# A change to a kernel

A Trainium2 kernel in raw Bass for eight cores. Each change is traced through the code before it is run; then its result is given, and at the end why.

## The inputs

From the reference program:

~~~python
kernel_name = 'mk_adj_preln_d4_adj_r2_ec4d1a'
~~~

The reference program's inputs, by name, type and shape, before any split over the cores:

~~~text
x: float32 [8, 1024, 128]
adj: int32 [8, 1024, 1024]
nodemask: float32 [8, 1024]
L0_gnn_weight: float32 [3, 128, 128]
L0_gnn_w_ih: float32 [384, 128]
L0_gnn_w_hh: float32 [384, 128]
L0_gnn_b_ih: float32 [384]
L0_gnn_b_hh: float32 [384]
L1_gnn_Wq: float32 [128, 128]
L1_gnn_Wk: float32 [128, 128]
L1_gnn_Wv: float32 [128, 128]
L1_gnn_Wo: float32 [128, 128]
L1_gnn_bo: float32 [128]
L2_gnn_W: float32 [128, 128]
L2_gnn_a: float32 [256, 1]
L3_gnn_W: float32 [128, 128]
L3_gnn_a: float32 [256, 1]
~~~

## The kernel

This version passes the check below. Parts that the changes do not touch are left out, as marked.

~~~python
from contextlib import ExitStack
from itertools import zip_longest
import concourse.bass as bass
from concourse import mybir
F32, BF16, F16, I32 = mybir.dt.float32, mybir.dt.bfloat16, mybir.dt.float16, mybir.dt.int32
ACT = mybir.ActivationFunctionType
ALU = mybir.AluOpType
P = 128
G, N, D = 8, 1024, 128
T = N // P
HALF = N // 2
TH = T // 2
LAYERS = 3
HEADS, HD = 8, 16
PAIRS = HEADS // 2
SLOT = 32
# ... lines 17 to 19 left out
ROWS = HD * len(Q_BLOCKS)
TOPS = 2
GROUP = P // 2
REST = HD * 2 * (PAIRS - 1)
TOP_UNIT = 64.0
LOW_TOP = -float(2 ** 21)
UNITS = 2 * PAIRS
ROW_BANKS, SCORE_BANKS = 3, 4
LAG = T // 2
UNIT_STEPS = T * PAIRS + LAG
AHEAD = 6
# ... lines 31 to 33 left out
LOWEST = -3.0e38
LOW_F2 = -float(2 ** 70)
YBUFS, GBUFS = 8, 4
STEPS = 2 * T
RELUS_AHEAD = 4
# ... lines 39 to 47 stand in the diff
STAGES = T
H_SCALE = float(2 ** 12)
PROBS = 16
OW = 132
GRU_COLS = {"ident": P, "wih_t": 3 * D, "w0_t": LAYERS * D, "whh_t": 3 * D, "bih": 3, "bhh": 3}
LATE_COLS = {"gat_wt": 2 * D, "gat_a": 4, "gat_arep": 4 * P, "wq": P + REST, "wk": P + REST, "wv": D, "wo": D,
# ... lines 54 to 59 left out
def build(nc, x, adj, adj_t, nodemask, gru_pack, late_pack, gat_w, out):
    with ExitStack() as ctx:
# ... lines 62 to 65 left out
        gru_s = sb("gru_s", [P, sum(GRU_COLS.values())])
        late_s = sb("late_s", [P, sum(LATE_COLS.values())])
        ident_s, wih_s, w0t_s, whh_s, bih_s, bhh_s = columns_of(gru_s, GRU_COLS)
        w0t_s = w0t_s.rearrange("p (l d) -> p l d", l=LAYERS)
        gwt_s, ga_s, garep_s, wq_s, wk_s, wv_s, wo_s, wo_last_s, bo_s, slotsum_s, rowparts_s = columns_of(late_s, LATE_COLS)
# ... lines 71 to 73 left out
        wo_last_s = wo_last_s.rearrange("p (b d) -> p b d", b=2)
# ... lines 75 to 79 left out
        identb_s = sb("identb_s", [P, P], BF16)
        minus_s = sb("minus_s", [PARTS, P], BF16)
        alone_col = sb("alone_col", [P, T], BF16)
# ... lines 83 to 109 left out
        xs = sb("xs", [P, T, D])
# ... lines 111 to 123 left out
        vp = sb("vp", [P, T, HEADS, SLOT])
        rowmax = sb("rowmax", [P, 2, PAIRS, 2 * T])
# ... lines 126 to 128 left out
        pvs = stage[:, 2:4, :].rearrange("p a (b n) -> p (a b) n", b=2).bitcast(F32)
        rl = stage[:, 4, 0:HALF].bitcast(F32)
        first_hi = stage[:, 5, :].bitcast(F16).rearrange("p (i n) -> p i n", i=4)
        rcp = sb("rcp", [P, 4 * TH])
        ctxn = stage[:, 0:2, :].rearrange("p a (b n) -> p (a b) n", b=2).bitcast(F32)
# ... lines 134 to 138 left out
        psum = ctx.enter_context(nc.psum_tensor("banks", [P, 8, HALF], F32))
        halves = (slice(0, HALF), slice(HALF, N))
        quarters = (slice(0, HALF // 2), slice(HALF // 2, HALF))
# ... lines 142 to 146 left out
        result = ctxn[:, 0:2, :].rearrange("p a n -> p (a n)")
        aggT, rT, zT, tT, nT, wT, zhT = (workn[:, k, :] for k in range(1, 8))
        hs = workn[:, 5, :]
        ctx_all = xn[:, :, :].rearrange("p t d -> p (t d)")
        squares = q_rows[:, PAIRS - 1, 0:4 * (P + REST)].bitcast(F32).rearrange("p (k c) -> p k c", k=2)
# ... lines 152 to 154 left out
        gy, gp = work[:, 0:YBUFS, :], work[:, YBUFS:YBUFS + GBUFS, :]
        gup, gexp = work[:, 12:14, :], work[:, 14:16, :]
        gw_sum = k_rows[:, 2:4, :].bitcast(F32)
        bank_a, bank_b = ((0, 1), (2, 3)), ((2, 3), (0, 1))
# ... lines 159 to 165 stand in the diff
        def last_in_bank(u):
            return max((m for m in BANK_STEPS if m < u and score_bank(m) == score_bank(u)), default=None)
        def less_top_bank(k, half):
            return (wh_banks[k][2], f2_bank[0])[half]
        def sums(k, half):
            b = (bank_b, bank_a)[half][k][0]
# ... lines 172 to 178 left out
        names = ("chain var_ready rstd_ready norm_ready turned hT_ready "
                 "hs_ready hnat_ready hi_ready lo_ready agg_ready aggT_ready hn_ready r_ready "
                 "n_ready z_ready rT_ready zT_ready wT_ready t_ready nT_ready h_ready back_ready "
                 "rowsq_ready sumsq_psum sumsq_saved bounded grow_ready product_ready shrink_ready weights_grown units_in "
                 "first_ready first_hi_ready rows0_ready proj_ready part1_ready rest_ready part2_ready rows_in maxpart_ready maxrow_ready rowmax_done "
                 "later_low later_rows hsum_ready crossed_in lone_psum lone_ready vsum_psum vsum_saved vsum_cut vsum_in "
# ... lines 185 to 191 stand in the diff
        max_in = [sem(f"max_in{u}") for u in range(UNITS)]
        def row_uses(unit):
            hp, half = divmod(unit, 2)
            return [("row", unit, hp, half * TH + i, a, h) for i in range(TH) for a in range(2) for h in range(2)]
        lead_uses = row_uses(0) + [("max", 0)] + row_uses(1)[:AHEAD]
        step_uses = row_uses(1)[AHEAD:]
        for unit in range(2, UNITS):
            rows = row_uses(unit)
# ... lines 200 to 206 stand in the diff
        def score_at(n):
            return ROW_BANKS + n % SCORE_BANKS
        def streams(step):
            at = [(half, *divmod(step - half * LAG, T)) for half in range(2)]
            return [(half, hp, kt) for half, hp, kt in at if step >= half * LAG and hp < PAIRS]
        jobs = [(step, half, hp, kt, a) for step in range(UNIT_STEPS) for a in (0, 1) for half, hp, kt in streams(step)]
        first_job = [sum(1 for j in jobs if j[0] < step) for step in range(UNIT_STEPS + 1)]
        def unit_ends(step):
            return [2 * hp + half for half, hp, kt in streams(step) if kt == T - 1]
# ... lines 216 to 222 left out
        def rows_of(eng, keys, part):
            blocks, src, dst = ((Q_BLOCKS, qp, q_rows), (K_BLOCKS, kp, k_rows))[keys]
            eng.wait_ge(S[("part1_ready", "part2_ready")[part]], 2 * (keys + 1))
            for n, p in enumerate(blocks):
                if p == part:
                    for a in range(2):
                        eng.dma_start(dst[a * GROUP + n * HD:a * GROUP + (n + 1) * HD, 1:PAIRS, :],
                                      src[a * REST // 2:(a + 1) * REST // 2, part, :]).then_inc(S["rows_in"], 16)
        @block.sync
        def _(sp):
            sp.dma_start(xs[:, :, :], x).then_inc(x_in, 16)
# ... lines 234 to 243 left out
            sp.dma_start(mask_s[:, :], nodemask).then_inc(S["mask_in"], 16)
# ... lines 245 to 249 left out
            for a in range(2):
                for hp in range(1, PAIRS):
                    sp.dma_start(k_rows[a * GROUP + ROWS:a * GROUP + ROWS + TOPS, hp, :], top_units[:, :]).then_inc(S["units_in"], 16)
            def contexts(hp):
                sp.wait_ge(S["divided"], hp + 1)
                for j in range(4):
                    row = (2 * hp + j % 2) * HD
                    sp.dma_start(ctx_all[row:row + HD, halves[j // 2]], ctxn[SLOT * j:SLOT * j + HD, hp, :]).then_inc(S["ctx_in"], 16)
# ... lines 258 to 274 left out
            for h in range(2):
                sp.wait_ge(S["result_ready"], h + 1)
# ... lines 277 to 280 left out
        def _(pool):
# ... lines 282 to 288 left out
            pool.memset(qp[:, 0, 0:HALF], 1.0).then_inc(filled_s, 1)
# ... lines 290 to 317 left out
            pool.tensor_scalar(product[:], grow[:, 0:1], grow[:, 1:2], HD ** 0.5, ALU.mult, ALU.mult).then_inc(S["product_ready"], 1)
# ... lines 319 to 345 left out
        def _(dve):
            v = nc.vector
            links = [0]
            def link(ins):
                links[0] += 1
                ins.then_inc(S["chain"], 1)
                dve.wait_ge(S["chain"], links[0])
# ... lines 353 to 362 left out
            def normalise_steps(h, summed=False):
                ts = range(h * TH, (h + 1) * TH)
                c = slice(h * TH, (h + 1) * TH)
                mark, before = chain()
                if not summed:
                    for t in ts:
                        last = v.bn_stats(stats[:, t, :], xs[:, t, :])
                    mark(last)
                    yield
                    before()
                for t in ts:
                    last = v.bn_aggr(mv[:, t, :], stats[:, t, :])
                mark(last)
                yield
                before()
                v.tensor_scalar(var[:, c], mv[:, c, 1], EPS, None, ALU.add).then_inc(S["var_ready"], 1)
                norms[0] += 1
                n = norms[0]
                yield
                dve.wait_ge(S["rstd_ready"], n)
                for t in ts:
                    v.tensor_scalar(xn[:, t, :], xs[:, t, :], mv[:, t, 0:1], rstd[:, t:t + 1],
                                    ALU.subtract, ALU.mult).then_inc(S["norm_ready"], 1)
            def normalise(*hs, summed=False):
                for _ in zip_longest(*(normalise_steps(h, summed) for h in hs)):
                    pass
            def flat(tiles, h):
                return tiles[:, h * TH:(h + 1) * TH, :].rearrange("p t d -> p (t d)")
            dve.wait_ge(x_in, 16)
            normalise(0, 1)
            for h in range(2):
                dve.wait_ge(S["norm_ready"], TH * (h + 1))
                v.tensor_scalar(hs[:, halves[h]], flat(xn, h), 0.0, H_SCALE, ALU.max, ALU.mult).then_inc(S["hs_ready"], 1)
            dve.wait_ge(gru_in, 16 * len(gru_loads))
            v.tensor_tensor(brz_s[:], bih_s[:], bhh_s[:], ALU.add).then_inc(consts_ready, 1)
            dve.wait_ge(consts_ready, 1)
            v.tensor_scalar(nbz_s[:], brz_s[:, 1:2], -1.0, None, ALU.mult).then_inc(consts_ready, 1)
# ... lines 400 to 412 left out
            v.tensor_copy(identb_s[:], ident_s[:]).then_inc(consts_ready, 1)
            v.tensor_copy(identh_s[:], ident_s[:]).then_inc(consts_ready, 1)
            v.tensor_scalar(minus_ident[:], ident_s[:], -1.0, None, ALU.mult).then_inc(consts_ready, 1)
            for l in range(LAYERS):
                for h in range(2):
                    c = halves[h]
                    if l:
                        dve.wait_ge(S["hi_ready"], 2 * l + h + 1)
                        v.scalar_tensor_tensor(out=h_lo[:, c], in0=psum[:, h, :], scalar=H_SCALE, in1=h_hi[:, c],
                                               op0=ALU.mult, op1=ALU.subtract).then_inc(S["lo_ready"], 1)
                if l == 1:
# ... lines 424 to 428 left out
                    v.tensor_scalar(minus_lows[:], ident_s[:], qmask_s, None, ALU.mult).then_inc(consts_ready, 1)
                for h in range(2):
# ... lines 431 to 436 left out
                    v.tensor_tensor(tT[:, c], psum[:, 2 + h, :], tT[:, c], ALU.add).then_inc(S["t_ready"], 1)
# ... lines 438 to 441 left out
                    link(v.tensor_tensor(tT[:, c], nT[:, c], wT[:, c], ALU.mult))
                    v.tensor_tensor(hT[:, c], tT[:, c], zhT[:, c], ALU.add).then_inc(S["h_ready"], 1)
            for h in range(2):
                dve.wait_ge(S["back_ready"], h + 1)
                link(v.tensor_tensor(flat(xs, h), psum[:, h, :], flat(xs, h), ALU.add))
            normalise(0, 1)
            for i, (keys, h, bank) in enumerate(FIRST_ROWS):
                dve.wait_ge(S["first_hi_ready"], i + 1)
                v.scalar_tensor_tensor(out=(q_rows, k_rows)[keys][:, 0, halves[h]], in0=first_hi[:, i, :], scalar=(qmask_s, kmask_s)[keys],
                                       in1=psum[:, bank, :], op0=ALU.mult, op1=ALU.add).then_inc(S["rows0_ready"], 1)
            for t in range(T):
                dve.wait_ge(stage_used[t], 1)
            def empty(use):
                n, kind = slot_at[use], use[0]
                bank = slot_bank(n)
                dve.wait_ge(S["slot_ready"], n + 1)
                if kind == "row":
                    _, unit, hp, t, a, h = use
                    if n >= 2:
                        dve.wait_ge(S["slot_free"], n - 1)
                    v.tensor_tensor_reduce(junk[:, n % 2, 0:HALF], psum[:, bank, :], noedge[:, t, halves[h]], 1.0, LOWEST,
                                           ALU.add, ALU.max, rowmax[:, h, hp, a * T + t:a * T + t + 1]
                                           ).then_inc(S["slot_free"], 1)
                elif kind == "max":
                    unit = use[1]
                    if unit >= 2:
                        dve.wait_ge(max_in[unit - 2], 16 * 2)
                    v.tensor_copy(maxrow[:, unit % 2, :], psum[0:2 * TOPS * TH, bank, :].bitcast(F16)[:, 0:P]
                                  ).then_inc(S["slot_free"], 1)
                    dve.wait_ge(S["slot_free"], n + 1)
                    dve.sem_inc(S["maxrow_ready"], 1)
                elif kind == "sum":
                    hp = use[1]
                    if hp:
                        dve.wait_ge(S["slot_free"], slot_at[("sum", hp - 1)] + 1)
                    link(v.reciprocal(rl[:], psum[:, bank, :]))
# ... lines 478 to 505 stand in the diff
                tops = [rowmax[:, h, hp, :].rearrange("p (a t) -> p a t", a=2)[:, :, half * TH:(half + 1) * TH] for h in range(2)]
                rest = maxrest[:, unit % 2, :].rearrange("p (a t) -> p a t", a=2)
                parts = maxpart[:, unit % 2, :].rearrange("p (a c t) -> p a c t", a=2, c=TOPS)
                dve.wait_ge(S["slot_free"], slot_at[("row", unit, hp, half * TH + TH - 1, 1, 1)] + 1)
                link(v.scalar_tensor_tensor(out=rest, in0=tops[0], scalar=LOW_TOP, in1=tops[1], op0=ALU.max, op1=ALU.max))
                link(v.tensor_scalar(parts[:, :, 0, :], rest, 1.0 / TOP_UNIT, None, ALU.mult))
# ... lines 512 to 518 stand in the diff
                    v.reciprocal(shrink[:], product[:]).then_inc(S["shrink_ready"], 1)
                empty(use)
                if use[0] == "row" and use[1] >= 1 and use[3:] == ((use[1] % 2) * TH + TH - 1, 1, 1):
                    cut_maxima(use[1])
            dve.wait_ge(S["slot_free"], slot_at[("row", 1, 0, T - 1, 1, 1)] + 1)
            link(v.tensor_tensor(gm[:], rowmax[:, 0, 0, 0:T], rowmax[:, 1, 0, 0:T], ALU.max))
# ... lines 525 to 532 stand in the diff
                half_maxima[0] += 1
                if n >= 2:
                    dve.wait_ge(S["rowmax_done"], n - 1)
                v.tensor_tensor_reduce(junk[:, n % 2, 0:HALF], psum[:, f2_bank[h], :], noedge[:, t, halves[h]], 1.0, LOW_F2,
                                       ALU.add, ALU.max, mf2h[:, h, t:t + 1]).then_inc(S["rowmax_done"], 1)
            for k in range(2):
                def row_maxima(t):
                    for h in range(2):
                        half_maximum(t, h)
                def maxima(half):
                    c = slice(half * TH, (half + 1) * TH)
                    part = [top_parts[:, c, p] for p in range(PARTS)]
                    dve.wait_ge(S["rowmax_done"], 2 * T * k + (FIRSTS[k] + TH, 2 * T)[half])
                    link(v.tensor_tensor(mf2[:, c], mf2h[:, 0, c], mf2h[:, 1, c], ALU.max))
                    dve.wait_ge(S["fcol_saved"], WH_BANKS * (k + 1))
                    v.tensor_scalar(gm[:, c], mf2[:, c], SLOPE, None, ALU.mult).then_inc(S["small"], 1)
                    link(v.scalar_tensor_tensor(out=gx[:, c], in0=mf2[:, c], scalar=1.0 - SLOPE, in1=fcol[:, c, 0],
                                                op0=ALU.mult, op1=ALU.add))
                    dve.wait_ge(S["small"], 2 * k + half + 1)
                    link(v.scalar_tensor_tensor(out=gx[:, c], in0=gx[:, c], scalar=0.0, in1=gm[:, c], op0=ALU.max, op1=ALU.add))
                    link(v.tensor_copy(part[0], gx[:, c]))
                    link(v.tensor_tensor(gx[:, c], gx[:, c], part[0], ALU.subtract))
                    link(v.tensor_copy(part[1], gx[:, c]))
                    v.tensor_tensor(part[2], gx[:, c], part[1], ALU.subtract).then_inc(S["top_ready"], 1)
                def exponent(u):
                    y = gy[:, u % YBUFS, :]
                    if u in ROW_STEPS:
                        dve.wait_ge(S["wsum_ready"], k * len(ROW_STEPS) + ROW_STEPS.index(u) + 1)
                        dve.wait_ge(S["rowrelu_ready"], k * len(ROW_STEPS) + ROW_STEPS.index(u) + 1)
                        v.tensor_tensor(y, gw_sum[:, ROW_STEPS.index(u) % 2, :], y, ALU.add).then_inc(S["arg_ready"], 1)
# ... lines 563 to 565 left out
                    v.scalar_tensor_tensor(out=y, in0=psum[:, score_bank(u), :], scalar=fcol[:, u % T, 2:3], in1=y,
                                           op0=ALU.add, op1=ALU.add).then_inc(S["arg_ready"], 1)
                def masked_row(u):
# ... lines 569 to 572 left out
                    v.scalar_tensor_tensor(out=gw_sum[:, ROW_STEPS.index(u) % 2, :], in0=noedge_t[:, t, halves[half]],
                                           scalar=fcol[:, t, 2:3], in1=psum[:, less_top_bank(k, half), :],
                                           op0=ALU.add, op1=ALU.add).then_inc(S["wsum_ready"], 1)
                def epilogue_steps(half):
                    c = slice(half * TH, (half + 1) * TH)
                    o = sums(k, half)
                    mark, before = chain()
                    dve.wait_ge(S["gpv_step"], k * STEPS + (half + 1) * T)
                    mark(v.reciprocal(rinv[:, c].rearrange("p (b t) -> p b t", b=2), o[:, :, :, D]))
                    yield
                    before()
                    if k == 0:
                        dve.wait_ge(S["mask_in"], 16)
                        mark(v.tensor_tensor(rinv[:, c], rinv[:, c], mask_s[:, c], ALU.mult))
                        yield
                        before()
                    for b in range(2):
                        last = v.tensor_tensor(gup[:, half, b * 2 * D:(b + 1) * 2 * D].rearrange("p (t d) -> p t d", t=2),
                                               o[:, b, :, 0:D], rinv[:, half * TH + 2 * b:half * TH + 2 * b + 2, None].to_broadcast([P, 2, D]),
                                               ALU.mult)
                    last.then_inc(S["gout_ready"], 1)
                    yield
                    dve.wait_ge(S["gout_ready"], 2 * k + half + 1)
                    x_h = flat(xs, half)
                    if k == 0:
                        dve.wait_ge(S["less_one"], half + 1)
                        mark(v.scalar_tensor_tensor(out=x_h, in0=gup[:, half, :], scalar=0.0, in1=x_h, op0=ALU.max, op1=ALU.add))
                        yield
                        before()
                        dve.wait_ge(S["elu_out"], half + 1)
                        mark(v.scalar_tensor_tensor(out=x_h, in0=gexp[:, half, :], scalar=1.0, in1=x_h, op0=ALU.min, op1=ALU.add))
                        yield
                        before()
# ... lines 606 to 615 stand in the diff
                maxima(0)
                for h in range(FIRSTS[k] - TH, 2):
                    half_maximum(TH, h)
                first_half = epilogue_steps(0)
                for u in range(STEPS):
# ... lines 621 to 625 left out
                    elif u == 4:
                        maxima(1)
                    elif u == T + 4:
                        for _ in range(3 if k == 0 else 2):
                            next(first_half, None)
                    elif u in (T + 5, T + 6):
                        next(first_half, None)
                for _ in first_half:
                    pass
                next_norm = normalise_steps(0) if k == 0 else iter(())
                for _ in range(NORM_FIRST):
                    next(next_norm, None)
# ... lines 638 to 653 stand in the diff
            def turn_in(k, banks=(0, 1), hs=(0, 1)):
                for h in hs:
                    act.wait_ge(S["turned"], 2 * k + h + 1)
                    a.activation(hT[:, h * HALF:(h + 1) * HALF], psum[:, banks[h], :], ACT.Relu).then_inc(S["hT_ready"], 1)
# ... lines 658 to 660 left out
            turn_in(0)
# ... lines 662 to 684 left out
            for k in range(2):
                a.activation(warep_s[:, k, 0, :], psum[:, 6 + k, 0:P], ACT.Copy, scale=1.0 - SLOPE).then_inc(S["gfold_ready"], 1)
                a.copy(warep_s[:, k, 1, :], psum[:, 6 + k, P:2 * P]).then_inc(S["gfold_ready"], 1)
                a.activation(gw_s[:, k, D:D + 2], psum[:, 6 + k, 2 * P:2 * P + 2], ACT.Copy, scale=1.0 - SLOPE
                             ).then_inc(S["gfold_ready"], 1)
                a.activation(gw_s[:, k, D + 2:D + 3], psum[:, 6 + k, 2 * P + 1:2 * P + 2], ACT.Copy, scale=SLOPE
                             ).then_inc(S["gfold_ready"], 1)
# ... lines 692 to 722 left out
            for h in range(2):
                a.activation(workn[:, h, 0:HALF], hT[:, halves[h]], ACT.Copy, accum_out=hsum[:, h:h + 1]).then_inc(S["hsum_ready"], 1)
# ... lines 725 to 729 left out
            def save(unit):
                hp, half = divmod(unit, 2)
                rows = slice(half * GROUP, (half + 1) * GROUP)
                act.wait_ge(S["pv_done"], hp * T + half * LAG + T)
                a.copy(pvs[rows, hp, :], psum[rows, 7, :]).then_inc(S["pair_saved"], 1)
            a.activation(exp_first[:], nbz_s[:], ACT.Exp)
            act.wait_ge(S["shrink_ready"], 1)
            for n, (step, half, hp, kt, _) in enumerate(jobs):
                if step >= 2 and n == first_job[step]:
                    for unit in unit_ends(step - 2):
                        save(unit)
                act.wait_ge(S["score_ready"], n + 1)
                if n >= PROBS:
# ... lines 743 to 748 stand in the diff
                def projected(b):
                    tiles = slice(b * PER_BANK, min((b + 1) * PER_BANK, T))
                    n = tiles.stop - tiles.start
                    return tiles, psum[:, wh_banks[k][b], 0:n * WEXT].rearrange("p (t c) -> p t c", c=WEXT)
# ... lines 753 to 765 left out
                    a.activation(gy[:, u % YBUFS, :], f1row[:, halves[u // T]], ACT.Relu, bias=fcol[:, u % T, 1:2]
                                 ).then_inc(S["relu_ready"], 1)
                def top_rows(half):
                    act.wait_ge(S["top_psum"], 2 * k + half + 1)
# ... lines 770 to 776 stand in the diff
                        f1_row(h)
                else:
                    f1_row(0)
                    columns(0)
                    states(0)
                    turn_in(3, bank_a[1], (1,))
# ... lines 783 to 796 left out
                for u in range(STEPS):
                    act.wait_ge(S["arg_ready"], k * STEPS + u + 1)
                    if u >= GBUFS:
                        act.wait_ge(S["gpv_step"], k * STEPS + u - GBUFS + 1)
# ... lines 801 to 805 left out
                    if k == 0 and u == T + 5:
                        act.wait_ge(S["gout_ready"], 1)
                        a.activation(gexp[:, 0, :], gup[:, 0, :], ACT.Exp).then_inc(S["elu_out"], 1)
                if k == 0:
                    turn_in(3, bank_a[1], (0,))
                    act.wait_ge(S["gout_ready"], 2)
                    a.activation(gexp[:, 1, :], gup[:, 1, :], ACT.Exp).then_inc(S["elu_out"], 1)
        @block.tensor
        def _(pe):
            mm = nc.tensor.matmul
            def keep_warm(n, bank, source=edge01[:, 0, :]):
                for _ in range(n):
                    mm(psum[:, bank, :], source[:, 0:P], source[:, 0:HALF], start=True, stop=True)
            def turn_out(k, banks=(0, 1), hs=(0, 1)):
                for h in hs:
                    for t in range(TH):
                        pe.wait_ge(S["norm_ready"], k * T + h * TH + t + 1)
                        last = nc.tensor.transpose(psum[:, banks[h], t * P:(t + 1) * P], xn[:, h * TH + t, :], ident_s[:])
                    last.then_inc(S["turned"], 1)
# ... lines 825 to 852 left out
            def input_gates(l, h):
                c = halves[h]
                pe.wait_ge(S["lo_ready"], 2 * l + h + 1)
                mm(psum[:, h, :], whh_s[:, 2 * D:3 * D], hT[:, c], start=True, stop=True).then_inc(S["hn_ready"], 1)
                pe.wait_ge(S["aggT_ready"], 2 * l + h + 1)
                mm(psum[:, 4 + h, :], wfold_s[:, l, 0:D], aggT[:, c], start=False, stop=True).then_inc(S["r_ready"], 1)
                mm(psum[:, 2 + h, :], wfold_s[:, l, 2 * D:3 * D], aggT[:, c], start=True, stop=True).then_inc(S["n_ready"], 1)
                mm(psum[:, 6 + h, :], wfold_s[:, l, D:2 * D], aggT[:, c], start=False, stop=True).then_inc(S["z_ready"], 1)
# ... lines 861 to 883 left out
            mm(psum[:, 4, 0:2], ones_s[:], rowsq[:], start=True, stop=True).then_inc(S["sumsq_psum"], 1)
            def lone_rows(h):
                for t in range(T):
                    pe.wait_ge(noedge_t_ready, t + 1)
                    last = mm(psum[0:PARTS, 5 - h, :], ones_b[:], noedge_t[:, t, halves[h]], start=(t == 0), stop=(t == T - 1))
# ... lines 889 to 894 left out
            for k in range(2):
                mm(psum[:, 6 + k, 0:2 * P], gwt_s[:, k, :], garep_s[:, k, :, :].rearrange("p c n -> p (c n)"), start=True, stop=True)
                last = mm(psum[:, 6 + k, 2 * P:2 * P + 2], gwt_s[:, k, :], ga_s[:, k, :], start=True, stop=True)
# ... lines 898 to 900 left out
            keep_warm(WARM_QKV, 2)
            turn_out(1)
            def slots_free(n):
                before = [m for m in range(n) if slot_bank(m) == slot_bank(n)]
                if before:
                    pe.wait_ge(S["slot_free"], before[-1] + 1)
            def row_product(use):
                _, unit, hp, t, a, h = use
                rows = slice(a * GROUP, a * GROUP + ROWS)
                return mm(psum[:, slot_bank(slot_at[use]), :], q_rows[rows, hp, t * P:(t + 1) * P],
                          k_rows[rows, hp, halves[h]], start=True, stop=True)
            def fill(use):
                n, kind = slot_at[use], use[0]
                bank = slot_bank(n)
                slots_free(n)
                if kind == "row":
                    last = row_product(use)
                elif kind == "max":
                    pe.wait_ge(S["maxpart_ready"], use[1] + 1)
                    last = nc.tensor.transpose(psum[0:2 * TOPS * TH, bank, :].bitcast(F16)[:, 0:P],
                                               maxpart[:, use[1] % 2, :], identh_s[:])
                elif kind == "sum":
# ... lines 923 to 957 stand in the diff
                              wv_s[:], start=True, stop=True)
                last.then_inc(S["v_psum"], 1)
            def mask(n):
                _, half, hp, kt, a = jobs[n]
                if n >= SCORE_BANKS:
                    pe.wait_ge(S["prob_ready"], n - SCORE_BANKS + 1)
                for r in range(2):
                    rows, cols = slice(r * GROUP, (r + 1) * GROUP), slice((r ^ half) * GROUP, ((r ^ half) + 1) * GROUP)
                    edges = (noedge_t[rows, kt, halves[0]], crossed[rows, kt, :])[half]
                    mm(psum[cols, score_at(n), :], identb_s[rows, rows], edges, start=True, stop=False, skip_group_check=True)
            def score(n):
                _, half, hp, kt, a = jobs[n]
                rows = slice(a * GROUP, a * GROUP + ROWS + TOPS)
                mm(psum[:, score_at(n), :], k_rows[rows, hp, kt * P:(kt + 1) * P], q_rows[rows, hp, halves[half]],
                   start=False, stop=True, skip_group_check=True).then_inc(S["score_ready"], 1)
            def context(step):
                pe.wait_ge(S["prob_ready"], first_job[step + 1])
                if step == 0:
                    pe.wait_ge(S["vsum_in"], 16)
                ns = range(first_job[step], first_job[step + 1])
                for n in ns:
                    _, half, hp, kt, a = jobs[n]
                    if kt == 0:
                        if hp:
                            pe.wait_ge(S["pair_saved"], 2 * hp + half - 1)
                        j = 2 * half + a
                        mm(psum[SLOT * j:SLOT * (j + 1), 7, :], vsum_rows[:, 2 * hp + a, :], lone[:, halves[half]],
                           start=True, stop=False, skip_group_check=True)
                for n in ns:
                    _, half, hp, kt, a = jobs[n]
                    j = 2 * half + a
                    last = mm(psum[SLOT * j:SLOT * (j + 1), 7, :], vp[:, kt, 2 * hp + a, :], work[:, n % PROBS, :],
                              start=False, stop=(kt == T - 1), skip_group_check=True)
                last.then_inc(S["pv_done"], 1)
            pe.wait_ge(S["weights_grown"], 2)
            for i, (keys, h, bank) in enumerate(FIRST_ROWS):
                pe.wait_ge(S["hT_ready"], 2 + h + 1)
                mm(psum[:, bank, :], w_rows[keys][:, 0:P], hT[:, halves[h]], start=True, stop=True).then_inc(S["first_ready"], 1)
            pe.wait_ge(S["lone_ready"], 2)
            pe.wait_ge(S["gfold_ready"], 2 * 4)
# ... lines 998 to 1008 left out
            def project_rest(keys, h):
                if keys:
                    pe.wait_ge(S["v_ready"], 1)
                mm(psum[0:REST, rest_bank[keys][h], :], w_rows[keys][:, P:P + REST], hT[:, halves[h]], start=True, stop=False,
                   skip_group_check=True).then_inc(S["proj_ready"], 1)
            def rest_low(keys):
                for h in range(2):
                    pe.wait_ge(S["part1_ready"], 2 * keys + h + 1)
                    mm(psum[0:REST, rest_bank[keys][h], :], minus_ident[0:REST, 0:REST], (qp, kp)[keys][0:REST, 0, halves[h]],
                       start=False, stop=True, skip_group_check=True).then_inc(S["rest_ready"], 1)
# ... lines 1019 to 1024 left out
            rows = iter(lead_uses)
# ... lines 1026 to 1051 left out
            for _ in range(AHEAD - ROW_BANKS):
                keep_warm(WARM_AHEAD, 7)
                next_rows(1)
            keep_warm(WARM_SCORES, 7)
            todo = step_uses[:last_max] + [("turn",)] + step_uses[last_max:]
            for step in range(UNIT_STEPS):
                for half, hp, kt in streams(step):
# ... lines 1059 to 1062 left out
                ns = list(range(first_job[step], first_job[step + 1]))
                for turn in range(2):
                    rows = []
                    while todo and len(rows) < 2:
                        if todo[0][0] == "sum" and step < T * todo[0][1] + LAG + T + 2:
                            break
                        use = todo.pop(0)
                        if use[0] == "turn":
                            break
                        if use[0] == "row":
                            rows.append(use)
                        else:
                            fill(use)
                            if use[0] == "sum":
                                break
                    a = 1 - rows[0][4] if rows else turn
                    now = [n for n in ns if jobs[n][4] == a]
                    if not todo and len(ns) == 2:
                        now = ns if turn == 0 else []
                    if rows and rows[0] == row_uses(2)[0]:
                        pe.wait_ge(S["rows_in"], 16 * ROW_LOADS)
                        pe.wait_ge(S["units_in"], 16 * 2 * (PAIRS - 1))
                    for n in now:
                        mask(n)
                    for i in range(2):
                        if i < len(rows):
                            slots_free(slot_at[rows[i]])
# ... lines 1090 to 1104 stand in the diff
                    return mm(psum[:, bank, :], minus_s[0:rows.shape[0], :], rows, start=False, stop=True, skip_group_check=True)
                def columns_of(f, bank, h):
                    return mm(psum[:, bank, :], warep_s[:, k, f, :], hT[:, halves[h]], start=True, stop=(f == 1), skip_group_check=True)
                def f2_of(h):
                    pe.wait_ge(S["hT_ready"], 2 * (2 + k) + h + 1)
                    columns_of(1, f2_bank[h], h).then_inc(S["f2_ready"], 1)
# ... lines 1111 to 1114 left out
                def states_of(ts):
                    for t in ts:
                        b = wh_banks[k][t // PER_BANK]
                        last = mm(psum[:, b, t % PER_BANK * WEXT:(t % PER_BANK + 1) * WEXT], hT[:, t * P:(t + 1) * P],
                                  gw_s[:, k, :], start=True, stop=True)
# ... lines 1120 to 1128 stand in the diff
                else:
                    pe.wait_ge(S["arg_ready"], k * STEPS)
                    turn_out(2 + k, a_banks, (0,))
                    f2_of(0)
                    f1_of(0)
                    pe.wait_ge(S["gout_ready"], 2 * k)
                    states_of(tiles_of(0))
                    keep_warm(WARM_HALF, f1_bank[1])
                    turn_out(2 + k, a_banks, (1,))
                    f2_of(1)
# ... lines 1139 to 1141 left out
                def gat_scores(u):
# ... lines 1143 to 1146 left out
                    elif b in f2_bank:
                        pe.wait_ge(S["rowmax_done"], 2 * (k + 1) * T)
                    mm(psum[:, b, :], identb_s[:], noedge_t[:, t, halves[half]], start=True, stop=False, skip_group_check=True)
# ... lines 1150 to 1154 left out
                    if u in (1, T):
                        if half:
                            pe.wait_ge(S["rowmax_done"], 2 * (k + 1) * T)
                        mm(psum[:, less_top_bank(k, half), :], minus_s[:], top_row[:, halves[half]], start=True, stop=True
                           ).then_inc(S["lesstop_psum"], 1)
                def continue_rows():
                    pe.wait_ge(S["wh_ready"], WH_BANKS * (k + 1))
                    keep_warm(WARM_ROWS, wh_banks[k][2])
# ... lines 1163 to 1169 left out
                pe.wait_ge(S["rowmax_done"], 2 * k * T + FIRSTS[k] + TH)
# ... lines 1171 to 1175 left out
                for u in range(STEPS):
# ... lines 1177 to 1184 left out
                    if u == T:
                        pe.wait_ge(S["wsum_ready"], k * len(ROW_STEPS) + sum(m < T for m in ROW_STEPS))
# ... lines 1187 to 1190 left out
                    last.then_inc(S["gpv_step"], 1)
# ... lines 1192 to 1241 left out
        for core in range(G):
# ... lines 1243 to 1249 left out
~~~

## The check

Each version is built for the chip and then run in the instruction-level simulator with its race detector on. The run must end, and the outputs must be finite and agree with the reference within bounds. A version can fail by a data race, a semaphore race, a deadlock, NaN or inf, wrong values, a read of memory that it has not written, or a refusal by the build. The simulator fills memory that was never written with NaN and refuses most reads of bytes that still belong to an earlier tile.

## Change 1, to the kernel above

~~~diff
--- before.py
+++ after.py
@@ -39,9 +39,9 @@
 TOP_AT = 5
 ROW_STEPS = (9, 11, 13, 15)
 BANK_STEPS = tuple(u for u in range(STEPS) if u not in ROW_STEPS)
-FIRSTS = (TH, TH + 1)
+FIRSTS = (TH + 1, TH + 1)
 NORM_FIRST = 3
-WARM_START, WARM_FOLD, WARM_QKV, WARM_TOPS, WARM_AHEAD, WARM_SCORES, WARM_NORM, WARM_HALF = 21, 13, 7, 8, 2, 3, 20, 5
+WARM_START, WARM_FOLD, WARM_QKV, WARM_TOPS, WARM_AHEAD, WARM_SCORES, WARM_NORM, WARM_HALF = 21, 13, 7, 8, 2, 3, 6, 5
 WARM_MAXIMA, WARM_ROWS = ((2, 2), (4, 4)), 4
 WEXT = D + 3
 PER_BANK = 3
@@ -159,7 +159,7 @@
         wh_banks = tuple((b[0], b[1], a[0]) for a, b in zip(bank_a, bank_b))
         WH_BANKS = len(wh_banks[0])
         f1_bank, f2_bank = (4, 7), (5, 6)
-        last_sums, spread = 7, (4, 5, 6, 7)
+        wo_bank, sums_bank, spread = ((0, 0), (3, 6)), 2, ((1, 2), (4, 7))
         def score_bank(u):
             n = BANK_STEPS.index(u)
             return (4, 7)[n % 2] if u < T else (4, 7, 6)[n % 3]
@@ -185,7 +185,7 @@
                  "slot_ready slot_free v_psum v_ready score_ready prob_ready pv_done pair_saved "
                  "wh_psum wh_ready f2_ready f1_psum f1_ready fcol_saved alone_ready alone_psum alone_saved "
                  "small less_one top_ready top_psum toprow_ready lesstop_psum wsum_ready rowrelu_ready gscore_ready relu_ready arg_ready gprob_ready "
-                 "gpv_step gout_ready elu_out result_ready mask_in divided ctx_in rcp_ready spread_ready last_divided wo_ready gfold_ready").split()
+                 "gpv_step gout_ready elu_out result_ready mask_in divided ctx_in last_summed rcp_ready spread_ready last_divided wo_ready gfold_ready").split()
         S = {n: sem(n) for n in names}
         stage_in = [sem(f"stage_in{k}") for k in range(STAGES)]
         stage_used = [sem(f"stage_used{k}") for k in range(STAGES)]
@@ -200,7 +200,7 @@
             step_uses += rows[:2] + [("max", unit - 1)] + rows[2:]
         last_max = len(step_uses)
         step_uses += [("max", UNITS - 1)] + [("sum", hp) for hp in range(PAIRS - 1)]
-        slot_order = lead_uses + step_uses + [("sum", PAIRS - 1), ("wo",)]
+        slot_order = lead_uses + step_uses
         slot_at = {u: n for n, u in enumerate(slot_order)}
         def slot_bank(n):
             return n % ROW_BANKS
@@ -478,28 +478,26 @@
                     v.tensor_tensor(ctxn[:, hp, :], pvs[:, hp, :], rl[:], ALU.mult).then_inc(S["slot_free"], 1)
                     dve.wait_ge(S["slot_free"], n + 1)
                     dve.sem_inc(S["divided"], 1)
-            def last_contexts():
-                n = slot_at[("sum", PAIRS - 1)]
-                hp = PAIRS - 1
-                dve.wait_ge(S["slot_ready"], n + 1)
-                link(v.reciprocal(rcp[:], psum[:, last_sums, 0:4 * TH]))
-                v.tensor_copy(rl[:].rearrange("p (c r) -> p c r", r=SLOT), rcp[:, :, None].to_broadcast([P, 4 * TH, SLOT])
+            def last_sums(h):
+                c, r = slice(2 * TH * h, 2 * TH * (h + 1)), slice(HALF // 2 * h, HALF // 2 * (h + 1))
+                dve.wait_ge(S["last_summed"], h + 1)
+                link(v.reciprocal(rcp[:, c], psum[:, sums_bank, c]))
+                v.tensor_copy(rl[:, r].rearrange("p (c r) -> p c r", r=SLOT), rcp[:, c, None].to_broadcast([P, 2 * TH, SLOT])
                               ).then_inc(S["rcp_ready"], 1)
-                def divide(i):
-                    c = slice(i * P, (i + 1) * P)
-                    dve.wait_ge(S["spread_ready"], i + 1)
-                    v.tensor_tensor(ctxn[:, hp, c], pvs[:, hp, c], psum[:, spread[i], 0:P], ALU.mult).then_inc(S["last_divided"], 1)
-                def add(i):
-                    dve.wait_ge(S["wo_ready"], i + 1)
-                    x_i = xs[:, i:T:TH, :]
-                    link(v.tensor_tensor(x_i, psum[:, i, 0:2 * P].rearrange("p (h d) -> p h d", h=2), x_i, ALU.add))
-                    for t in (i, i + TH):
+            def last_divide(h):
+                rows = slice(h * GROUP, (h + 1) * GROUP)
+                for b in range(2):
+                    dve.wait_ge(S["spread_ready"], 2 * h + b + 1)
+                    v.tensor_tensor(ctxn[rows, PAIRS - 1, quarters[b]], pvs[rows, PAIRS - 1, quarters[b]],
+                                    psum[rows, spread[h][b], quarters[b]], ALU.mult).then_inc(S["last_divided"], 1)
+            def last_add(h):
+                for b in range(2):
+                    ts = range(h * TH + 2 * b, h * TH + 2 * b + 2)
+                    x_b = flat(xs, h)[:, quarters[b]]
+                    dve.wait_ge(S["wo_ready"], 2 * h + b + 1)
+                    link(v.tensor_tensor(x_b, psum[:, wo_bank[h][b], quarters[b]], x_b, ALU.add))
+                    for t in ts:
                         last = v.bn_stats(stats[:, t, :], xs[:, t, :])
-                    return last
-                for i in range(TH):
-                    divide(i)
-                for i in range(TH):
-                    last = add(i)
                 link(last)
             def cut_maxima(unit):
                 hp, half = divmod(unit, 2)
@@ -512,7 +510,7 @@
                 v.scalar_tensor_tensor(out=parts[:, :, 1, :], in0=parts[:, :, 0, :], scalar=-TOP_UNIT, in1=rest,
                                        op0=ALU.mult, op1=ALU.add).then_inc(S["maxpart_ready"], 1)
             dve.wait_ge(noedge_t_ready, T)
-            for use in slot_order[:-2]:
+            for use in slot_order:
                 if use == ("max", 0):
                     cut_maxima(0)
                     dve.wait_ge(S["product_ready"], 1)
@@ -525,8 +523,13 @@
             v.tensor_scalar(alone_col[:], gm[:], NO_EDGE / 2, NO_EDGE, ALU.is_lt, ALU.mult).then_inc(S["alone_ready"], 1)
             dve.wait_ge(late_in, 16 * len(late_loads))
             link(v.tensor_tensor(xs[:, :, :], xs[:, :, :], bo_s[:, None, :].to_broadcast([P, T, D]), ALU.add))
-            last_contexts()
-            normalise(0, 1, summed=True)
+            last_sums(0)
+            last_divide(0)
+            last_add(0)
+            normalise(0, summed=True)
+            last_sums(1)
+            last_divide(1)
+            last_add(1)
             half_maxima = [0]
             def half_maximum(t, h):
                 n = half_maxima[0]
@@ -606,10 +609,19 @@
                     else:
                         v.scalar_tensor_tensor(out=result[:, halves[half]], in0=gup[:, half, :], scalar=0.0, in1=x_h,
                                                op0=ALU.max, op1=ALU.add).then_inc(S["result_ready"], 1)
+                def last_norm(summed):
+                    steps = normalise_steps(1, summed)
+                    for _ in range(NORM_FIRST - summed):
+                        next(steps)
+                    dve.wait_ge(S["f2_ready"], 1 if summed else 3)
+                    for t in range(2):
+                        half_maximum(t, 0)
+                    for _ in steps:
+                        pass
+                    for t in range(2, FIRSTS[k]):
+                        half_maximum(t, 0)
                 if k == 0:
-                    dve.wait_ge(S["f2_ready"], 1)
-                    for t in range(FIRSTS[0]):
-                        half_maximum(t, 0)
+                    last_norm(summed=True)
                 dve.wait_ge(S["f2_ready"], 2 * (k + 1))
                 for t in range(TH):
                     half_maximum(t, 1)
@@ -638,16 +650,7 @@
                 for _ in zip_longest(next_norm, epilogue_steps(1)):
                     pass
                 if k == 0:
-                    last_norm = normalise_steps(1)
-                    for _ in range(NORM_FIRST):
-                        next(last_norm)
-                    dve.wait_ge(S["f2_ready"], 3)
-                    for t in range(2):
-                        half_maximum(t, 0)
-                    for _ in last_norm:
-                        pass
-                    for t in range(2, FIRSTS[1]):
-                        half_maximum(t, 0)
+                    last_norm(summed=False)
         @block.scalar
         def _(act):
             a = nc.scalar
@@ -743,6 +746,7 @@
                     act.wait_ge(S["pv_done"], jobs[n - PROBS][0] + 1)
                 a.activation(work[:, n % PROBS, :], psum[:, score_at(n), :], ACT.Exp, scale=shrink[:]).then_inc(S["prob_ready"], 1)
             save(UNITS - 1)
+            turn_in(2, bank_a[0], (0,))
             act.wait_ge(S["alone_psum"], 1)
             a.copy(alone_row[:], psum[0:1, 7, :].bitcast(BF16)).then_inc(S["alone_saved"], 1)
             for k in range(2):
@@ -770,7 +774,7 @@
                     a.copy(top_row[:, halves[half]], psum[0:PARTS, bank_a[k][1], :].bitcast(BF16)[:, 0:HALF]
                            ).then_inc(S["toprow_ready"], 1)
                 if k == 0:
-                    turn_in(2, bank_a[0])
+                    turn_in(2, bank_a[0], (1,))
                     for b in range(WH_BANKS):
                         columns(b)
                     for h in range(2):
@@ -923,35 +927,44 @@
                     pe.wait_ge(S["pair_saved"], 2 * use[1] + 2)
                     last = mm(psum[:, bank, :], slotsum_s[:], pvs[:, use[1], :], start=True, stop=True)
                 last.then_inc(S["slot_ready"], 1)
-            def project(*ts):
+            def project(h):
                 rows = (PAIRS - 1) * 2 * HD
-                if ts[0] == 0:
-                    pe.wait_ge(S["slot_free"], slot_at[("sum", PAIRS - 2)] + 1)
+                if h:
+                    pe.wait_ge(S["prob_ready"], len(jobs))
+                else:
                     pe.wait_ge(S["ctx_in"], 16 * 4 * (PAIRS - 1))
-                    pe.wait_ge(S["prob_ready"], len(jobs))
-                for t in ts:
-                    mm(psum[:, t % TH, t // TH * P:(t // TH + 1) * P], ctx_all[0:rows, t * P:(t + 1) * P], wo_s[0:rows, :],
-                       start=(t < TH), stop=False, skip_group_check=True)
-            def project_last():
-                hp = PAIRS - 1
-                project(0, 1, 2)
-                pe.wait_ge(S["pair_saved"], UNITS)
                 for i in range(TH):
-                    last = mm(psum[:, last_sums, 4 * i:4 * (i + 1)], pvs[:, hp, i * P:(i + 1) * P], slotsum_s[:, 0:P:SLOT],
-                              start=True, stop=True)
-                last.then_inc(S["slot_ready"], 1)
-                project(3, 4, 5)
-                pe.wait_ge(S["rcp_ready"], 1)
+                    t = h * TH + i
+                    mm(psum[:, wo_bank[h][i // 2], i * P:(i + 1) * P], ctx_all[0:rows, t * P:(t + 1) * P], wo_s[0:rows, :],
+                       start=(i == 0 or i == 2 * h), stop=False, skip_group_check=True)
+            def sum_last(h):
+                rows = slice(h * GROUP, (h + 1) * GROUP)
+                pe.wait_ge(S["slot_free"], slot_at[("sum", PAIRS - 2)] + 1)
+                pe.wait_ge(S["pair_saved"], UNITS - 1 + h)
                 for i in range(TH):
-                    mm(psum[:, spread[i], 0:P], rl[:, i * P:(i + 1) * P], ident_s[:],
-                       start=True, stop=True).then_inc(S["spread_ready"], 1)
-                project(6, 7)
+                    n = 2 * (TH * h + i)
+                    last = mm(psum[:, sums_bank, n:n + 2], pvs[rows, PAIRS - 1, i * P:(i + 1) * P],
+                              slotsum_s[rows, h * GROUP:(h + 1) * GROUP:SLOT], start=True, stop=True)
+                last.then_inc(S["last_summed"], 1)
+            def spread_last(h):
+                rows = slice(h * GROUP, (h + 1) * GROUP)
+                pe.wait_ge(S["rcp_ready"], h + 1)
                 for i in range(TH):
-                    pe.wait_ge(S["last_divided"], i + 1)
-                    for h in range(2):
-                        last = mm(psum[:, i, h * P:(h + 1) * P], ctxn[:, hp, i * P:(i + 1) * P], wo_last_s[:, h, :],
-                                  start=False, stop=True, skip_group_check=True)
-                    last.then_inc(S["wo_ready"], 1)
+                    n = (TH * h + i) * GROUP
+                    last = mm(psum[rows, spread[h][i // 2], i * P:(i + 1) * P], rl[:, n:n + GROUP], ident_s[:], start=True, stop=True)
+                    if i % 2:
+                        last.then_inc(S["spread_ready"], 1)
+            def project_last(h):
+                rows = slice(h * GROUP, (h + 1) * GROUP)
+                for i in range(TH):
+                    if i % 2 == 0:
+                        pe.wait_ge(S["last_divided"], 2 * h + i // 2 + 1)
+                    last = mm(psum[:, wo_bank[h][i // 2], i * P:(i + 1) * P], ctxn[rows, PAIRS - 1, i * P:(i + 1) * P], wo_last_s[rows, h, :],
+                              start=False, stop=(i == TH - 1 or i % 2 == h == 1), skip_group_check=True)
+                    if h and i % 2:
+                        last.then_inc(S["wo_ready"], 1)
+                if not h:
+                    last.then_inc(S["wo_ready"], 2)
             def values(h):
                 for t in range(TH):
                     last = mm(psum[:, 5 + h, t * P:(t + 1) * P], hT[:, (h * TH + t) * P:(h * TH + t + 1) * P],
@@ -1090,15 +1103,26 @@
                             row_product(rows[i]).then_inc(S["slot_ready"], 1)
                         if i < len(now):
                             score(now[i])
+                    if turn and step == UNIT_STEPS - 3:
+                        sum_last(0)
+                    elif turn and step == UNIT_STEPS - 2:
+                        spread_last(0)
+                        project(0)
+                    elif turn and step == UNIT_STEPS - 1:
+                        project_last(0)
                     if step and turn:
                         context(step - 1)
             context(UNIT_STEPS - 1)
-            project_last()
-            pe.wait_ge(S["alone_ready"], 1)
-            for t in range(T):
-                last = nc.tensor.transpose(psum[0:1, 7, :].bitcast(BF16)[:, t * P:(t + 1) * P], alone_col[:, t:t + 1], identb_s[:])
-            last.then_inc(S["alone_psum"], 1)
-            keep_warm(WARM_NORM, 4)
+            project(1)
+            sum_last(1)
+            turn_out(2, bank_a[0], (0,))
+            spread_last(1)
+            project_last(1)
+            def turn_alone():
+                pe.wait_ge(S["alone_ready"], 1)
+                for t in range(T):
+                    last = nc.tensor.transpose(psum[0:1, 7, :].bitcast(BF16)[:, t * P:(t + 1) * P], alone_col[:, t:t + 1], identb_s[:])
+                last.then_inc(S["alone_psum"], 1)
             for k in range(2):
                 a_banks = bank_a[k]
                 def less_rows(bank, rows):
@@ -1120,9 +1144,11 @@
                         if t % PER_BANK == PER_BANK - 1 or t == T - 1:
                             last.then_inc(S["wh_psum"], 1)
                 if k == 0:
-                    turn_out(2 + k, a_banks)
-                    for h in range(2):
-                        f2_of(h)
+                    f2_of(0)
+                    turn_alone()
+                    keep_warm(WARM_NORM, 4)
+                    turn_out(2 + k, a_banks, (1,))
+                    f2_of(1)
                     states_of(range(T))
                     for h in range(2):
                         f1_of(h)
~~~

### Trace

1. Hunks in order.
   - Constants: `FIRSTS` becomes (5, 5) and `WARM_NORM` becomes 6.
   - Banks: `wo_bank` ((0,0),(3,6)), `sums_bank` 2, `spread` ((1,2),(4,7)).
   - A semaphore `last_summed` is added, and the two tail entries leave `slot_order`.
   - DVE: `last_contexts` splits into `last_sums`, `last_divide` and `last_add` per half h. `normalise(0, summed=True)` sits between the halves, and `last_norm` serves half 1.
   - ACT: `turn_in(2, ...)` is split around the `alone_psum` wait.
   - PE: `project`, `sum_last`, `spread_last` and `project_last` run per half, with h=0 inside steps 33 to 35. `turn_alone` moves after `f2_of(0)`.

2. Step numbers. `UNIT_STEPS` = 8*4+4 = 36. Unit 6 (hp 3, half 0) ends at step 31 and unit 7 at step 35. ACT saves unit 6 at the first job of step 33, waiting `pv_done` >= 32. `context(31)` is issued in step 32, so that is available. PE in step 33 runs `sum_last(0)`, waiting `pair_saved` >= 7. No cycle: the save needs only earlier PE work.

3. Are the row banks 0 to 2 free by step 33? Remaining rows number 10 + 96, at most four a step, so they end near step 27. The last sum (hp 2) needs step >= 16+4+8+2 = 30. `sum_last` waits `slot_free` for that last slot, and DVE frees slots in order. Banks 0, 1 and 2 are drained.

4. Shapes of the sums. For h=1, i=3, n = 14, so columns 14:16 receive two columns from `slotsum_s[rows, 64:128:32]`. `last_sums(1)` reads columns 8:16. Its copy fills `rl[:, 256:512]`, 8 columns of 32. `spread_last(1)`, i=3, reads n = 448:512. Everything lines up. The reciprocal is linked before the copy that reads `rcp`.

5. Bank 2 carries both the sums and `spread[0][1]`. Can DVE be reading when PE writes? `spread_last(0)` waits `rcp_ready` >= 1, after the reciprocal. `sum_last(1)` writes bank 2 again only after `project_last(0)` waited `last_divided` >= 2, so both reads of h=0 have ended. Its start flag clears bits, not data, and nothing there accumulates.

6. Accumulation in `wo_bank`. For h=0 only i=0 starts. The Trainium skill's PSUM page states that `first_mm` clears the whole bank's bits on the written quadrants, so i=1..3 overwrite and `project_last(0)` adds. For h=1 the starts are i=0 (bank 3) and i=2 (bank 6), with stops at i=1 and 3. For h=0 the expression `i % 2 == h == 1` is false, leaving the stop at i=3; `wo_ready` rises by 2 only then, so DVE does not read while the bank is still being written.

7. That increment of 2 comes from a matmul. The Trainium skill lists compute increments of 1. No printed line shows a larger one from an engine instruction, so a refusal cannot be shown; some risk remains. Numerically 2 satisfies waits 1 and 2, and h=1 continues to 3 and 4.

8. Scores in banks 3 to 6. `project(1)` waits `prob_ready` >= len(jobs), so ACT has read every score before banks 3 and 6 are written; `spread[1][0]` = 4 is covered by the same wait. Bank 7: `sum_last(1)` waits `pair_saved` >= 8, so the last save is done before `spread_last(1)` writes it.

9. `ctx_all` aliases `xn`. Does `normalise(0)` overwrite columns PE still reads? It writes tiles 0..3. `project(0)` reads tiles 0..3 and precedes `project_last(0)` on PE; matmuls complete in program order, and `last_add(0)` waits `wo_ready`. `project(1)` reads tiles 4..7 only. Half 1 of `xn` is written in `last_norm`, after `wo_ready` 4. The context DMAs were awaited by `ctx_in` in `project(0)`.

10. `turn_out(2, bank_a[0], (0,))` writes bank 0, which DVE read in `last_add(0)`. It waits `norm_ready` 17..20, raised after that linked add. Half 1 writes bank 1, read in `last_divide(0)`, long before `norm_ready` 21.

11. Progress of the tail. PE: `context(35)`, `project(1)`, `sum_last(1)`, `turn_out` half 0, `spread_last(1)`. DVE: `normalise(0)`, then `last_sums(1)`, with `last_summed` 2 already issued. ACT: save of unit 7, then `turn_in` on `turned` 5, giving `hT_ready` 5. `f2_of(0)` waits 5; only afterwards `turn_alone` raises `alone_psum`, for which ACT then waits. No cycle. ACT computes no rstd there, so DVE does not wait on ACT; the rstd producer stands in omitted lines, but the order half 0, half 1 and the count per half are unchanged.

12. `turn_alone` writes bank 7 after `last_divided` 4, and `keep_warm` writes bank 4 under the same wait. `f2_of(0)` uses bank 5, free since `project(1)`. `f2_of(1)` uses bank 6, read by `last_add(1)`; its `hT_ready` 6 follows `norm_ready` 24, after that add. `states_of` takes banks 2, 3 and 0 later still, after ACT read bank 0. A later write to bank 7 follows `hT_ready` 6, which ACT raises after its alone copy.

13. `last_norm`. With `summed=True` two `next` calls pass bn_aggr and the variance; with False three. Tiles 0 and 1 are reduced, then the generator finishes, then tiles 2..4. Maxima issued: 5 + 4 = 9, matching `FIRSTS[k] + TH` on both DVE and PE. `range(1, 2)` then adds only h=1 of tile 4, so tile 4 h=0 is not repeated. At the end of k=0, `FIRSTS[k]` is 5, equal to the old `FIRSTS[1]`.

14. `project_last(h)` contracts 64 partitions at 0 or 64 for `ctxn` and `wo_last_s` alike. `last_divide` keeps in and out on the same rows with one PSUM input. Could dropping the other 64 rows lose terms? Columns i of half h come only from slots 2h and 2h+1, which are those rows.

15. `rl` reuse: the last "sum" slot waits `slot_free` n+1 before DVE moves on, so the earlier read is over. `stats` is filled per half and `link(last)` precedes bn_aggr.

16. Weighing: no fault found. The riskiest accesses are `xn` half 0 overwriting contexts, closed by `dve.wait_ge(S["wo_ready"], h * 2 + b + 1)` in effect, and bank 2's double use, closed by the `rcp_ready` and `last_divided` waits. The increment of 2 and the unseen rstd lines are the residual doubt. The forecast is a pass.

Verdict before the run: it passes the check (chance of passing: 77 in 100).

### Result

The version passed the check.

## Why change 1 passed

A near version failed with a data race:

~~~text
PsumBankConflict: PSUM bank conflict (core 0): DVE READ(banks) and the earlier PE WRITE(banks) both use PSUM bank 1, partitions 0-31, and nothing orders them: the earlier instruction is PE instruction #940 and engine DVE is only synchronized with PE instructions through #938.
Prior Instruction I-3476 :  PE Matmult out=[dt.float32@banks_set+896:[[4096, 64], [1, 128]]] in=[dt.float32@gru_s_set:[[1286, 128], [1, 128]], dt.float32@stage_set+4288:[[8192, 128], [1, 64]]] start_tensor_calc=True stop_tensor_calc=True tile_size=(128, 64) tile_position=(0, 0)  update:S[spread_ready]++1
[cut]
~~~

From that version to this one:

~~~diff
--- before.py
+++ after.py
@@ -160,5 +160,5 @@
         WH_BANKS = len(wh_banks[0])
         f1_bank, f2_bank = (4, 7), (5, 6)
-        wo_bank, sums_bank, spread = (0, 3), 2, ((1, 1), (4, 7))
+        wo_bank, sums_bank, spread = ((0, 0), (3, 6)), 2, ((1, 2), (4, 7))
         def score_bank(u):
             n = BANK_STEPS.index(u)
@@ -496,5 +496,5 @@
                     x_b = flat(xs, h)[:, quarters[b]]
                     dve.wait_ge(S["wo_ready"], 2 * h + b + 1)
-                    link(v.tensor_tensor(x_b, psum[:, wo_bank[h], quarters[b]], x_b, ALU.add))
+                    link(v.tensor_tensor(x_b, psum[:, wo_bank[h][b], quarters[b]], x_b, ALU.add))
                     for t in ts:
                         last = v.bn_stats(stats[:, t, :], xs[:, t, :])
@@ -936,6 +936,6 @@
                 for i in range(TH):
                     t = h * TH + i
-                    mm(psum[:, wo_bank[h], i * P:(i + 1) * P], ctx_all[0:rows, t * P:(t + 1) * P], wo_s[0:rows, :],
-                       start=(i == 0), stop=False, skip_group_check=True)
+                    mm(psum[:, wo_bank[h][i // 2], i * P:(i + 1) * P], ctx_all[0:rows, t * P:(t + 1) * P], wo_s[0:rows, :],
+                       start=(i == 0 or i == 2 * h), stop=False, skip_group_check=True)
             def sum_last(h):
                 rows = slice(h * GROUP, (h + 1) * GROUP)
@@ -960,8 +960,10 @@
                     if i % 2 == 0:
                         pe.wait_ge(S["last_divided"], 2 * h + i // 2 + 1)
-                    last = mm(psum[:, wo_bank[h], i * P:(i + 1) * P], ctxn[rows, PAIRS - 1, i * P:(i + 1) * P], wo_last_s[rows, h, :],
-                              start=False, stop=(i == TH - 1), skip_group_check=True)
-                    if i % 2:
+                    last = mm(psum[:, wo_bank[h][i // 2], i * P:(i + 1) * P], ctxn[rows, PAIRS - 1, i * P:(i + 1) * P], wo_last_s[rows, h, :],
+                              start=False, stop=(i == TH - 1 or i % 2 == h == 1), skip_group_check=True)
+                    if h and i % 2:
                         last.then_inc(S["wo_ready"], 1)
+                if not h:
+                    last.then_inc(S["wo_ready"], 2)
             def values(h):
                 for t in range(TH):
~~~

The easiest place to break is a PSUM bank that DVE drains in two halves of 256 columns (the code's `quarters`) while PE fills the second. `spread_last(0)` raises `spread_ready` after i=1 and again after i=3. `last_divide(0)` starts its b=0 read at the first count, when the matmuls for i=2 and i=3 may still be running.

The near version had `spread = ((1, 1), (4, 7))`. Its message shows the PE write at `banks_set+896`. Since 896 = 512 + 384, this is bank 1, column 384, the i=3 spread matmul #940, with DVE synchronized only through #938 (likely i=1). The cut message does not print the DVE instruction, but the printed code leaves only the b=0 divide: the b=1 divide waits for the count that #940 itself raises. Columns differ, but the PSUM skill page makes bank × quadrant the unit of collision, and the message likewise names bank 1, partitions 0-31.

`((1, 2), (4, 7))` sends i=2 and i=3 to bank 2 instead. Bank 2 held the sums, but `pe.wait_ge(S["rcp_ready"], h + 1)` puts the write after the reciprocal has read them.

The output projection gets the same care. Half 0 keeps one bank and raises `wo_ready` by 2 only after its last matmul. Half 1 signals per pair, into separate banks 3 and 6. Sharing a bank there with per-pair signals is not run on its own.

On a chip. No chip run of this version is shown, and a pass in the simulator leaves that open.

The trace in hindsight. The forecast was right. Steps 5 and 6 come nearest to deciding it. Step 6 closes the shared `wo_bank` by the late increment of 2. Step 5 closes the reuse of bank 2, but never asks whether the b=0 divide can overlap the i=2 and i=3 spread matmuls, which is the near version's fault; the split into banks 1 and 2 is left unexamined.

The result settles step 7's doubt for the build and simulator: an increment of 2 on a matmul is accepted. Step 11 rests in part on the rstd producer, which stands in left-out lines; the pass shows no hang in the simulator.

To carry over. When a PSUM result is split into parts signalled separately, check that no later part is written into the bank and quadrant that an engine reads after the earlier signal, unless the writer first waits for that read. Different columns do not separate them: use another bank or quadrant, signal only after the last write, or make the later write wait for the read.
